# A change to a kernel

A Trainium2 kernel in Tile for eight cores. Each change is traced through the code before it is run; then its result is given, and at the end why.

## The inputs

From the reference program:

~~~python
kernel_name = 'mk_conv_preact_d2_conv_nhwc96_ab3936'
~~~

The reference program's inputs, by name, type and shape, before any split over the cores:

~~~text
x: bfloat16 [16, 64, 64, 96]
L0_conv_W1: bfloat16 [384, 96]
L0_conv_b1: bfloat16 [384]
L0_conv_W2: bfloat16 [96, 384]
L0_conv_b2: bfloat16 [96]
L0_conv_coef: bfloat16 [384, 3]
L1_conv_W_in: bfloat16 [384, 96]
L1_conv_conv_w: bfloat16 [192, 3]
L1_conv_conv_b: bfloat16 [192]
L1_conv_W_x: bfloat16 [38, 192]
L1_conv_W_dt: bfloat16 [192, 6]
L1_conv_b_dt: bfloat16 [192]
L1_conv_A_log: bfloat16 [192, 16]
L1_conv_D: bfloat16 [192]
L1_conv_W_out: bfloat16 [96, 192]
~~~

## The kernel

This version passes the check below. Parts that the changes do not touch are left out, as marked.

~~~python
import numpy as np
import concourse.bass as bass
import concourse.tile as tile
from concourse import mybir
BF = mybir.dt.bfloat16
F32 = mybir.dt.float32
AF = mybir.ActivationFunctionType
OP = mybir.AluOpType
H = W = 64
C = 96
L = H * W
HID = 384
NH, NW = 97, 98
NWH = NW // 2
DI, NS, DTR = 192, 16, 6
KP = 512
NCH = L // (2 * KP)
WCOL = L // 2 + 4
def input_shard_spec():
    return {"x": (("core_a", "core_b", "hbm"), None, None, None)}
def _up(n):
    k = np.arange(-32, 33)
    a = 2 * np.pi * (np.arange(n)[:, None] / n - np.arange(64)[None, :] / 64)
    return np.cos(a[:, :, None] * k).sum(-1) / 64
def _down(n):
    k = np.arange(-32, 33)
    r = np.where(np.abs(k) == 32, 0.5, 1.0)
    a = 2 * np.pi * (np.arange(64)[:, None] / 64 - np.arange(n)[None, :] / n)
    return (np.cos(a[:, :, None] * k) * r).sum(-1) / n
def _tables():
    cols, parts = {}, []
    def put(name, a):
        t = np.zeros((128, a.shape[1]), np.float32)
        t[: a.shape[0]] = a
        cols[name] = (sum(p.shape[1] for p in parts), a.shape[1])
        parts.append(t)
# ... lines 37 to 49 left out
def kernel(tc, ins, outs):
    nc = tc.nc
    V, S, G, PE, SP = nc.vector, nc.scalar, nc.gpsimd, nc.tensor, nc.sync
# ... lines 53 to 57 left out
    with ExitStack() as es:
        const = es.enter_context(tc.sbuf_pool(name="const", bufs=1))
        big = es.enter_context(tc.sbuf_pool(name="big", bufs=1))
        wk = es.enter_context(tc.sbuf_pool(name="wk", bufs=2))
        ps = es.enter_context(tc.psum_pool(name="ps", bufs=1))
        dram = es.enter_context(tc.tile_pool(name="dram", bufs=1, space=bass.MemoryType.DRAM))
        nbuf = {"A": 2, "B": 2, "Y": 2, "M": 2}
        def bank(tag, name="bk"):
            return ps.tile([128, 512], F32, name=name + tag, tag=tag, bufs=nbuf[tag])
        class Cyc:
            def __init__(self, tags):
                self.tags, self.i = tags, 0
            def __call__(self):
                self.i += 1
                return bank(self.tags[self.i % len(self.tags)])
        xws = {}
        def load_x(b):
            t = big.tile([64, 64, C], BF, name="xw%d" % b, tag="Y")
            for q in range(4):
                SP.dma_start(out=t[:, q * 16 : (q + 1) * 16, :], in_=ins["x"][b, q * 16 : (q + 1) * 16].rearrange("h w c -> w h c"))
            xws[b] = t
        load_x(0)
        tb = const.tile([128, tab.shape[1]], BF, name="tb")
        G.dma_start(out=tb[:], in_=tabd[:, :])
        gmt = const.tile([C, C], F32, name="gmt")
        SP.dma_start(out=gmt[:], in_=gmd[:, :])
        def T(name):
            o, n = cols[name]
            return tb[:, o : o + n]
        ident = T("ident")
        raw = big.tile([128, 2, WCOL], BF, name="raw", tag="dl1_1")
        rawf = raw[:].rearrange("p a b -> p (a b)")
        used = [0]
        def ld(parts, dims, src, eng=None, p0=0):
            n = int(np.prod(dims))
            v = rawf[p0 : p0 + parts, used[0] : used[0] + n]
            used[0] += n
            if len(dims) > 1:
                v = v.rearrange("p (a b) -> p a b", b=dims[-1])
            (eng or SP).dma_start(out=v, in_=src)
            return v
        def tmp(parts, dims):
            n = int(np.prod(dims))
            v = rawf[0:parts, used[0] : used[0] + n]
            used[0] += n
            return v.rearrange("p (a b) -> p a b", b=dims[-1]) if len(dims) > 1 else v
# ... lines 104 to 107 left out
        b1r = const.tile([C + 1, HID], BF, name="b1r")
        S.dma_start(out=b1r[C : C + 1, :], in_=ins["L0_conv_b1"][None, :])
# ... lines 110 to 115 left out
        def ldvec(name, src, n):
            t = const.tile([128, 2, n], BF, name=name + "b")
            SP.dma_start(out=t[:, 0, :], in_=src[0:128])
            SP.dma_start(out=t[0:64, 1, :], in_=src[128:192])
            SP.dma_start(out=t[64:128, 1, :], in_=src[128:192])
            f = const.tile([128, 2, n], F32, name=name)
            V.tensor_copy(f[:], t[:])
            return f
        convb = ldvec("convb", ins["L1_conv_conv_b"][:, None], 1)
        bdt = ldvec("bdt", ins["L1_conv_b_dt"][:, None], 1)
        Dv = ldvec("Dv", ins["L1_conv_D"][:, None], 1)
        Al = ldvec("Al", ins["L1_conv_A_log"], NS)
        cyc = Cyc(["M", "A", "M", "A", "A", "B"])
        def tr(out, in_, n_in, scale=None):
            t = cyc()
            f = in_.shape[-1]
            PE.matmul(t[0:f, 0:n_in], in_, ident[0:n_in, 0:n_in], start=True, stop=True)
            V.tensor_copy(out, t[0:f, 0:n_in])
        coff = const.tile([128, 3, 3], F32, name="coff")
        V.tensor_copy(coff[:], coef[:])
        b1f = const.tile([128, 3], F32, name="b1f")
        V.tensor_copy(b1f[:], b1c[:])
        b2f = const.tile([C, 1], F32, name="b2f")
        V.tensor_copy(b2f[:], b2c[:])
        w1T = const.tile([C, HID], BF, name="w1T")
        w2T = tmp(128, [3, C])
        w2c1 = tmp(128, [3, C])
        w2c2 = const.tile([128, 3, C], BF, name="w2c2")
        for t in range(3):
            tr(w1T[:, t * 128 : (t + 1) * 128], W1[:, t, :], 128)
            tr(w2T[:, t, :], W2[:, t * 128 : (t + 1) * 128], C)
            V.tensor_scalar(w2c1[:, t, :], w2T[:, t, :], coff[:, t, 1:2], None, OP.mult)
            V.tensor_scalar(w2c2[:, t, :], w2T[:, t, :], coff[:, t, 2:3], None, OP.mult)
        v0 = const.tile([128, 3], BF, name="v0")
        v0f = const.tile([128, 3], F32, name="v0f")
        V.tensor_tensor(v0f[:], coff[:, :, 1], b1f[:], OP.mult)
        V.tensor_tensor(v0[:], v0f[:], coff[:, :, 0], OP.add)
        pm = cyc()
        for t in range(3):
            PE.matmul(pm[0:C, 0:C], W1[:, t, :], w2c1[:, t, :], start=(t == 0), stop=(t == 2))
        Mt = const.tile([C, C], BF, name="Mt")
# ... lines 157 to 160 left out
        cst0 = const.tile([C, 1], F32, name="cst0")
        V.tensor_tensor(cst0[:], pm[0:C, 0:1], b2f[:], OP.add)
        mhalf = const.tile([C, 1], F32, name="mhalf")
        V.memset(mhalf[:], -0.5)
        def group_norm(st, b, tag):
            mv = wk.tile([C, 2], F32, name="mv")
            V.bn_aggr(mv[:], st[:])
            m2 = wk.tile([C, 2], F32, name="m2")
            V.tensor_copy(m2[:, 0:1], mv[:, 0:1])
            V.scalar_tensor_tensor(m2[:, 1:2], mv[:, 0:1], mv[:, 0:1], mv[:, 1:2], OP.mult, OP.add)
            yield
            pg = bank("M")
            PE.matmul(pg[0:C, 0:2], gmt[:], m2[:], start=True, stop=True)
            g = wk.tile([C, 2], F32, name="gg")
            S.copy(g[:], pg[0:C, 0:2])
            yield
            va = wk.tile([C, 2], F32, name="va")
            V.tensor_tensor(va[:, 0:1], g[:, 0:1], g[:, 0:1], OP.mult)
            V.tensor_tensor(va[:, 1:2], g[:, 1:2], va[:, 0:1], OP.subtract)
            ad = big.tile([C, 2], F32, name="ad%s%d" % (tag, b))
            V.tensor_scalar(va[:, 0:1], va[:, 1:2], 1e-5, None, OP.add)
            yield
            G.tensor_tensor(ad[:, 0:1], va[:, 0:1], mhalf[:], OP.pow)
            yield
            V.scalar_tensor_tensor(ad[:, 1:2], g[:, 0:1], -1.0, ad[:, 0:1], OP.mult, OP.mult)
            return ad
        x1s, xns = {}, {}
        def evac(i, out, in_):
            if i % 2 == 0:
                S.copy(out, in_)
            else:
                V.tensor_copy(out, in_)
        zts = []
        for i in range(2):
            z = big.tile([C + 1, 5 * NH], BF, name="zt%d" % i)
            G.memset(z[C : C + 1, :], 1.0)
            zts.append(z)
        def stage0(b, bk, both_ev):
            ev = (lambda i, o, n: evac(i, o, n)) if both_ev else (lambda i, o, n: S.copy(o, n))
            xT = big.tile([C, L], BF, name="xT", tag="xT")
            xwT = big.tile([64, C, H], BF, name="xwT%d" % b, tag="xP")
            st = wk.tile([C, 8, 6], F32, name="st")
            for q in range(8):
                if b not in xws:
                    load_x(b)
                xw = xws[b]
# ... lines 207 to 209 left out
                for h in range(8):
                    PE.matmul(t[0:C, h * 64 : (h + 1) * 64], xw[:, q * 8 + h, :], ident[0:64, 0:64], start=True, stop=True)
                ev(q, xT[:, q * 512 : (q + 1) * 512], t[0:C, :])
                yield
                V.bn_stats(st[:, q, :], xT[:, q * 512 : (q + 1) * 512])
            Y = big.tile([128, NWH, C], BF, name="Y", tag="Y")
            uw = T("uw")
            for c0 in range(0, C, 10):
                n = min(10, C - c0)
                t = bk()
                for c in range(c0, c0 + n):
# ... lines 221 to 223 left out
                yield
            ad = yield from group_norm(st, b, "g")
            w1s = big.tile([C + 1, HID], BF, name="w1s%d" % b)
            V.tensor_scalar(w1s[0:C, :], w1T[:], ad[:, 0:1], None, OP.mult)
            db = wk.tile([C, 1], BF, name="db")
            V.tensor_copy(db[:], ad[:, 1:2])
# ... lines 230 to 233 left out
            Ms = big.tile([C, C], BF, name="Ms%d" % b)
            V.tensor_scalar(Ms[:], Mt[:], ad[:, 0:1], None, OP.mult)
            t = bk()
            PE.matmul(t[0:C, 0:1], Mt[:], db[:], start=True, stop=True)
            cst = big.tile([C, 1], F32, name="cst%d" % b)
            V.tensor_tensor(cst[:], t[0:C, 0:1], cst0[:], OP.add)
            yield
            P = big.tile([NH, C, NW], BF, name="P", tag="xP")
# ... lines 242 to 244 left out
            def up(j):
                hf, i0 = jobs[j]
                n = min(5, NWH - i0)
                t = bk()
                for i in range(n):
                    PE.matmul(t[0:C, i * NH : (i + 1) * NH], Y[:, i0 + i, :], uh[hf], start=True, stop=True)
                Z = zts[j % 2]
                ev(1, Z[0:C, 0 : n * NH], t[0:C, 0 : n * NH])
            def one(j):
                n = min(5, NWH - jobs[j][1])
                sqs[j] = sq = wk.tile([128, 3, 5 * NH], BF, name="sq")
                for ht in range(3):
                    t = bk()
                    PE.matmul(t[:, 0 : n * NH], w1s[:, ht * 128 : (ht + 1) * 128], zts[j % 2][:, 0 : n * NH], start=True, stop=True)
                    S.activation(sq[:, ht, 0 : n * NH], t[:, 0 : n * NH], AF.Square)
                    yield
            def two(j):
                hf, i0 = jobs[j]
                n = min(5, NWH - i0)
                sq = sqs.pop(j)
                t = bk()
                for i in range(n):
                    for ht in range(3):
                        PE.matmul(t[0:NH, i * C : (i + 1) * C], sq[:, ht, i * NH : (i + 1) * NH], w2c2[:, ht, :], start=(ht == 0), stop=(ht == 2))
                w0 = hf * NWH + i0
                ev(1, P[:, :, w0 : w0 + n], t[0:NH, 0 : n * C].rearrange("p (w c) -> p c w", c=C))
# ... lines 271 to 279 left out
            R = big.tile([NW, H, C], BF, name="R", tag="Y")
# ... lines 281 to 287 left out
            x1 = big.tile([C, L + 8], BF, name="x1_%d" % b)
            st = wk.tile([C, 8, 6], F32, name="st")
# ... lines 290 to 302 left out
            xn = big.tile([C, L + 2], BF, name="xn", tag="xT")
# ... lines 304 to 316 left out
        cwf = const.tile([96, 2, 3], F32, name="cwf")
        V.tensor_copy(cwf[:], cw[:])
        WcT = const.tile([C, 3, 320], BF, name="WcT")
        WzT = const.tile([C, 320], BF, name="WzT")
        for w in (WcT[:, :, 128:192], WcT[:, :, 256:320], WzT[:, 128:192], WzT[:, 256:320]):
            G.memset(w, 0.0)
        def w2(w, ph):
            return w[:, 192 - 64 * ph : 320 - 64 * ph]
        def trw(w, t, in_):
            if t == 0:
                tr(w[:, 0:96], in_, 96)
            else:
                x_ = cyc()
                PE.matmul(x_[0:96, 0:96], in_, ident[0:96, 0:96], start=True, stop=True)
                V.tensor_copy(w[:, 96:128], x_[0:96, 0:32])
                V.tensor_copy(w[:, 192:256], x_[0:96, 32:96])
        for t in range(2):
            for k in range(3):
                wsc = wk.tile([96, C], BF, name="wsc")
# ... lines 336 to 341 left out
        def both(out, lhs_of, rhs):
            n = rhs.shape[-1]
            t = cyc()
            PE.matmul(t[:, 0:n], lhs_of(0, 128), rhs, start=True, stop=True)
            V.tensor_copy(out[:, 0, :], t[:, 0:n])
            t = cyc()
            PE.matmul(t[0:64, 0:n], lhs_of(128, 192), rhs, start=True, stop=True)
            PE.matmul(t[64:128, 0:n], lhs_of(128, 192), rhs, start=True, stop=True)
            V.tensor_copy(out[:, 1, :], t[:, 0:n])
        Wd = const.tile([128, 2, 320], BF, name="Wd")
# ... lines 352 to 354 left out
        def phases(src, n, name):
            t = const.tile([128, 2, n], BF, name=name)
            V.memset(t[:], 0.0)
            for ph in range(2):
                r = slice(64 * ph, 64 * ph + 64)
                V.tensor_copy(t[r, ph, :], src[r, 1, :])
            return t
        WdP = phases(Wd, 320, "WdP")
        WxT = const.tile([128, 2, 38], BF, name="WxT")
        both(WxT, lambda a, b: Wx[:, a:b], ident[0:38, 0:38])
        WoT = const.tile([128, 2, C], BF, name="WoT")
        both(WoT, lambda a, b: Wout[:, a:b], ident[0:C, 0:C])
        WoP = phases(WoT, C, "WoP")
        WB = const.tile([128, 2, 128], BF, name="WB")
        WC = const.tile([128, 2, 128], BF, name="WC")
# ... lines 370 to 372 left out
        WBP, WCP = phases(WB, 128, "WBP"), phases(WC, 128, "WCP")
        Ae = const.tile([128, 2, NS], F32, name="Ae")
        S.activation(Ae[:], Al[:], AF.Exp)
        Aneg = const.tile([128, 2, NS], BF, name="Aneg")
        V.tensor_scalar(Aneg[:], Ae[:], -1.0, None, OP.mult)
        selA = const.tile([128, 128, NS], BF, name="selA")
        V.tensor_tensor(selA[:], ident[:, :, None].to_broadcast([128, 128, NS]), Aneg[:, 0, None, :].to_broadcast([128, 128, NS]), OP.mult)
        two_i = wk.tile([128, 64], BF, name="two_i", bufs=1)
        V.tensor_tensor(two_i[:], ident[:, 0:64], ident[:, 64:128], OP.add)
        selP = const.tile([128, 64, NS], BF, name="selP")
        V.tensor_tensor(selP[:], two_i[:, :, None].to_broadcast([128, 64, NS]), Aneg[:, 1, None, :].to_broadcast([128, 64, NS]), OP.mult)
        Ag = const.tile([128, 24], BF, name="Ag")
        SP.dma_start(out=Ag[:], in_=ins["L1_conv_A_log"].rearrange("(g d) n -> (d n) g", d=8))
        Agf = const.tile([128, 24], F32, name="Agf")
        S.activation(Agf[:], Ag[:], AF.Exp)
        Acol = const.tile([128, 24], F32, name="Acol")
        V.tensor_scalar(Acol[:], Agf[:], -1.0, None, OP.mult)
        dD = const.tile([128, 2, 128], BF, name="dD")
        for h in range(2):
            V.tensor_scalar(dD[:, h, :], ident, Dv[:, h, 0:1], None, OP.mult)
        for _ in s0:
            pass
        mam = {}
        chain = [None]
        manual = [False]
        ublast = [None]
        def prelude(b, bk, bk3):
            xn = xns[b]
            a1 = {n: big.tile([128, 2, WCOL], BF, name=n + "1_%d" % b) for n in ("xc", "dl")}
            a2 = {n: big.tile([128, WCOL], BF, name=n + "2_%d" % b) for n in ("xc", "dl")}
            mam[b] = (a1, a2)
            for n in ("xc", "dl"):
                V.memset(a1[n][:, :, 0:2], 0.0)
                V.memset(a2[n][:, 0:2], 0.0)
            def off(ph, c):
                return (c * KP + 1) if ph == 0 else (c * KP + 2)
            def mv(ph, c, k):
                s = 2 * c * KP + ph + k
                return xn[:, s : s + 2 * KP - 1 : 2]
            def grouped(acts, mm):
                if manual[0]:
                    for f in acts:
                        f()
                    return
                after = mm
                with tc.high_priority():
                    for f in acts:
                        a_ = f()
                        if after is mm:
                            tc.add_manual_dep(a_.ins, mm.ins.name, mybir.DependencyInfo(mybir.DependencyClass.Sync, mybir.DependencyReason.DATA), reason="one table load")
                            after = chain[0]
                        if after is not None:
                            tc.add_manual_dep(a_.ins, after.ins.name, mybir.DependencyInfo(mybir.DependencyClass.NoSync, mybir.DependencyReason.DATA), reason="one table load")
                        after = a_
                chain[0] = after
            def act(dst, src, fn, bias):
                return lambda: S.activation(dst, src, fn, **({"bias": bias} if bias is not None else {}))
            def acts_of(n, fn, c, t, t2, bias):
                r = []
                for ph in range(2):
                    o = off(ph, c)
                    r.append(act(a1[n][:, ph, o : o + KP], t[ph][:, :], fn, bias[:, 0, :] if bias is not None else None))
                for ph in range(2):
                    o = off(ph, c)
                    q = slice(64 * ph, 64 * ph + 64)
                    r.append(act(a2[n][q, o : o + KP], t2[q, :], fn, bias[q, 1, :] if bias is not None else None))
                return r
            def silu(n, wts, bias, c):
                k_ = len(wts)
                t = []
                for ph in range(2):
                    t.append(bk())
                    for i, (w, k) in enumerate(wts):
                        PE.matmul(t[ph][:, :], w[:, 0:128], mv(ph, c, k), start=(i == 0), stop=(i == k_ - 1))
                    yield "hold"
                t2 = bk3()
                for i, (w, k) in enumerate(wts):
                    for ph in range(2):
                        mm = PE.matmul(t2[:, :], w2(w, ph), mv(ph, c, k), start=(i == 0 and ph == 0), stop=(i == k_ - 1 and ph == 1))
                grouped(acts_of(n, AF.Silu, c, t, t2, bias), mm)
                yield "cool"
            def wrap(n):
                V.tensor_copy(a1[n][:, 0, L // 2 + 1 : L // 2 + 2], a1[n][:, 0, 1:2])
                V.tensor_copy(a2[n][0:64, L // 2 + 1 : L // 2 + 2], a2[n][0:64, 1:2])
            def xc(c):
                yield from silu("xc", [(WcT[:, k, :], k) for k in range(3)], convb, c)
                if c == 0:
                    wrap("xc")
            def z(c):
                yield from silu("z", [(WzT[:, :], 2)], None, c)
                if c == 0:
                    wrap("z")
            def dl(c):
                t = []
                for ph in range(2):
                    t.append(bk())
                    o = off(ph, c)
                    PE.matmul(t[ph][:, :], Wd[:, 0, 0:128], a1["xc"][:, ph, o : o + KP], start=True, stop=False)
                    PE.matmul(t[ph][:, :], WdP[:, ph, 0:128], a2["xc"][:, c * KP + 1 + ph : c * KP + 1 + ph + KP], start=False, stop=True)
                    yield "hold"
                t2 = bk3()
                for ph in range(2):
                    o = off(ph, c)
                    PE.matmul(t2[:, :], w2(Wd[:, 0, :], ph), a1["xc"][:, ph, o : o + KP], start=(ph == 0), stop=False)
                    mm = PE.matmul(t2[:, :], w2(WdP[:, ph, :], ph), a2["xc"][:, c * KP + 1 + ph : c * KP + 1 + ph + KP], start=False, stop=(ph == 1))
                grouped(acts_of("dl", AF.Softplus, c, t, t2, bdt), mm)
                yield "cool"
                if c == 0:
                    wrap("dl")
            return {"xc": xc, "dl": dl, "z": z}
        dir2s = [big.tile([128, KP], BF, name="dir2_%d" % i) for i in range(2)]
        for t in dir2s:
            G.memset(t[64:128, :], 0.0)
        hcs = {b: big.tile([128, 24], F32, name="hc%d" % b) for b in range(2)}
        preps = {}
        usl, uul = slice(2, KP + 2), slice(1, KP + 1)
        def spans(c):
            k0 = c * KP
            return k0, slice(k0 + 2, k0 + 2 + KP), slice(k0 + 1, k0 + 1 + KP)
        def prep(b, c):
            a1, a2 = mam[b]
            k0, sh, un = spans(c)
            def bc(Wt, WtP, ph, sl):
                t = bank("M")
                PE.matmul(t[:, :], Wt[:, 0, :], a1["xc"][:, ph, sl], start=True, stop=False)
                PE.matmul(t[:, :], WtP[:, ph, :], a2["xc"][:, sl], start=False, stop=True)
                return t
            u1 = wk.tile([128, 2, KP + 2], BF, name="u1")
            u2 = wk.tile([128, KP + 2], BF, name="u2")
            sl = slice(k0, k0 + KP + 2)
            V.tensor_tensor(u1[:, 0, :], a1["dl"][:, 0, sl], a1["xc"][:, 0, sl], OP.mult)
            V.tensor_tensor(u1[:, 1, 1 : KP + 1], a1["dl"][:, 1, sh], a1["xc"][:, 1, sh], OP.mult)
            yield
            Bt = wk.tile([128, 2, KP], BF, name="Bt")
            Ct = wk.tile([128, 2, KP], BF, name="Ct")
            S.copy(Bt[:, 0, :], bc(WB, WBP, 0, un)[:, :])
            yield
            S.copy(Bt[:, 1, :], bc(WB, WBP, 1, sh)[:, :])
            V.tensor_tensor(u2[:], a2["dl"][:, sl], a2["xc"][:, sl], OP.mult)
            yield
            S.copy(Ct[:, 0, :], bc(WC, WCP, 0, sh)[:, :])
            yield
            S.copy(Ct[:, 1, :], bc(WC, WCP, 1, sh)[:, :])
            dp1 = wk.tile([128, KP], BF, name="dp1")
            V.tensor_tensor(dp1[:], a1["dl"][:, 0, un], a1["dl"][:, 1, sh], OP.add)
            yield
            cb = wk.tile([128, KP], BF, name="cb", bufs=1)
            V.tensor_tensor(cb[:], Ct[:, 0, :], bc(WB, WBP, 0, sh)[:, :], OP.mult)
            if c == NCH - 1:
                V.memset(Ct[:, 0, KP - 1 : KP], 0.0)
            dp2 = wk.tile([128, KP], BF, name="dp2")
            S.copy(dp2[0:64, :], a2["dl"][0:64, un])
            S.copy(dp2[64:128, :], a2["dl"][64:128, sh])
            yield
            pS = bank("M")
            PE.matmul(pS[:, :], T("eighth"), cb[:], start=True, stop=True)
            dir1 = wk.tile([128, KP], BF, name="dir1", bufs=1)
            dir2 = dir2s[c % 2]
            V.tensor_tensor(dir1[:], u1[:, 0, usl], pS[:, :], OP.mult)
            V.tensor_tensor(dir2[0:64, :], u2[0:64, usl], pS[0:64, :], OP.mult)
            preps[b, c] = (u1, u2, dp1, dp2, Bt, Ct, dir1, dir2)
            yield
        groups = [(b, c, g) for b in range(2) for c in range(NCH) for g in range(24)]
        NG = len(groups)
        gs = {}
        ygs = {}
        def at(i):
            b, c, gg = groups[i]
            a1, a2 = mam[b]
            k0, sh, un = spans(c)
            u1, u2, dp1, dp2, Bt, Ct, dir1, dir2 = preps[b, c]
            o = {"b": b, "c": c, "gg": gg, "Bt": Bt, "Ct": Ct}
            if gg < 16:
                r = slice(8 * gg, 8 * gg + 8)
                o["lS"] = selA[:, r].rearrange("p d n -> p (d n)")
                o["mS"] = dp1
                o["u"] = [(u1[r, :, 1 : KP + 1], 2)]
                o["d"] = [(a1["dl"][r, :, sh], 2)]
            else:
                g = gg - 16
                r, r2 = slice(8 * g, 8 * g + 8), slice(64 + 8 * g, 72 + 8 * g)
                o["lS"], o["mS"] = selP[:, r].rearrange("p d n -> p (d n)"), dp2
                o["u"] = [(u2[r, uul], 1), (u2[r2, usl], 1)]
                o["d"] = [(a2["dl"][r, sh], 1), (a2["dl"][r2, sh], 1)]
            return o
        def bcast(t, parts):
            for k, (src, n) in enumerate(parts):
                if n == 2:
                    for ph in range(2):
                        d = SP.dma_start(out=t[:, ph, :], in_=src[:, None, ph, :].to_broadcast([8, 16, KP]))
                else:
                    d = SP.dma_start(out=t[:, k, :], in_=src[:, None, :].to_broadcast([8, 16, KP]))
            return d
        def f_loadd(i):
            o = gs[i] = at(i)
            o["db"] = wk.tile([128, 2, KP], BF, name="dbc", bufs=3)
            bcast(o["db"], o["d"])
        def f_loadu(i):
            o = gs[i]
            o["ub"] = wk.tile([128, 2, KP], BF, name="ub", bufs=3)
            ublast[0] = bcast(o["ub"], o["u"])
        def f_exp(i):
            o = gs[i]
            t = o["tS"] = bank("A")
            PE.matmul(t[:, :], o["lS"], o["mS"][:], start=True, stop=True)
            ab = wk.tile([128, 2, KP], BF, name="ab", bufs=3)
            S.activation(ab[:], o["db"][:], AF.Exp, scale=Acol[:, o["gg"] : o["gg"] + 1])
            o["aE"], o["aO"] = ab[:, 0, :], ab[:, 1, :]
        def f_expS(i):
            o = gs[i]
            o["aS"] = wk.tile([128, KP], F32, name="aS")
            S.activation(o["aS"][:], o.pop("tS")[:, :], AF.Exp)
        def f_bb(i):
            o = gs[i]
            o["bb"] = wk.tile([128, 2, KP], BF, name="bb")
            V.tensor_tensor(o["bb"][:], o["ub"][:], o["Bt"][:], OP.mult)
        def f_m(i):
            o = gs[i]
            o["m"] = wk.tile([128, KP], BF, name="m", bufs=1)
            V.tensor_tensor(o["m"][:], o["aO"], o["bb"][:, 0, :], OP.mult)
        def f_pB(i):
            o = gs[i]
            o["pB"] = bank("B")
            PE.matmul(o["pB"][:, :], ident, o["bb"][:, 1, :], start=True, stop=False)
            PE.matmul(o["pB"][:, :], ident, o["m"][:], start=False, stop=True)
        def f_scan(i):
            o = gs[i]
            o["hh"] = wk.tile([128, KP], BF, name="hh")
            hc = hcs[o["b"]]
            gg = o["gg"]
            V.tensor_tensor_scan(o["hh"][:], o["aS"][:], o["pB"][:, :], 0.0 if o["c"] == 0 else hc[:, gg : gg + 1], OP.mult, OP.add)
        def f_q1(i):
            o = gs[i]
            gg = o["gg"]
            if o["c"] < NCH - 1:
                G.tensor_copy(hcs[o["b"]][:, gg : gg + 1], o["hh"][:, KP - 1 : KP])
            o["q1"] = wk.tile([128, KP], BF, name="q1")
            G.tensor_tensor(o["q1"][:], o["Ct"][:, 1, :], o["hh"][:], OP.mult)
        def f_ca(i):
            o = gs[i]
            o["ca"] = wk.tile([128, KP], BF, name="ca")
            G.tensor_tensor(o["ca"][:], o["Ct"][:, 0, :], o["aE"], OP.mult)
        def f_q0(i):
            o = gs[i]
            o["q0"] = wk.tile([128, KP], BF, name="q0")
            V.tensor_tensor(o["q0"][:], o["ca"][:], o["hh"][:], OP.mult)
        pYs = {}
        def f_y(i):
            o = gs.pop(i)
            b, c, gg = groups[i]
            a1, a2 = mam[b]
            k0, sh, un = spans(c)
            dir1, dir2 = preps[b, c][6:8]
            if gg == 0:
                pY = pYs[b, c, 0] = [bank("Y"), bank("Y")]
                PE.matmul(pY[0][:, :], dD[:, 0, :], a1["xc"][:, 0, sh], start=True, stop=False, skip_group_check=True)
                PE.matmul(pY[0][:, :], ident, dir1[:], start=False, stop=False, skip_group_check=True)
                PE.matmul(pY[1][:, :], dD[:, 0, :], a1["xc"][:, 1, sh], start=True, stop=False, skip_group_check=True)
            elif gg == 16:
                pY = pYs[b, c, 1] = [bank("Y")]
                PE.matmul(pY[0][:, :], dD[:, 1, :], a2["xc"][:, sh], start=True, stop=False, skip_group_check=True)
                PE.matmul(pY[0][:, :], ident, dir2[:], start=False, stop=False, skip_group_check=True)
            if gg < 16:
                yE, yO = pYs[b, c, 0]
                iE = iO = gg
            else:
                yE = yO = pYs[b, c, 1][0]
                iE, iO = gg - 16, gg - 8
            last = gg in (15, 23)
            PE.matmul(yE[:, :], s8[:, 120 - 8 * iE : 248 - 8 * iE], o["q0"][:], start=False, stop=last and gg == 15, skip_group_check=True)
            PE.matmul(yO[:, :], s8[:, 120 - 8 * iO : 248 - 8 * iO], o["q1"][:], start=False, stop=last, skip_group_check=True)
        def gate(b, c, part):
            a1, a2 = mam[b]
            k0, sh, un = spans(c)
            pY = pYs.pop((b, c, part))
            if part == 0:
                yg1 = wk.tile([128, 2, KP], BF, name="yg1", bufs=1)
                for ph in range(2):
                    V.tensor_tensor(yg1[:, ph, :], pY[ph][:, :], a1["z"][:, ph, sh], OP.mult)
                ygs[b, c] = [yg1]
            else:
                yg2 = wk.tile([128, KP], BF, name="yg2", bufs=1)
                V.tensor_tensor(yg2[:], pY[0][:, :], a2["z"][:, sh], OP.mult)
                ygs[b, c].append(yg2)
        def proj(b, c):
            x1 = x1s[b]
            k0, sh, un = spans(c)
            yg1, yg2 = ygs.pop((b, c))
            ob = wk.tile([128, 8, C], BF, name="ob", bufs=1)
            obv = ob[:].rearrange("p (q two) c -> p q two c", two=2)
            for ph in (1, 0):
                t = bank("M")
                for q in range(4):
                    o = t[:, q * C : (q + 1) * C]
                    x0 = 2 * k0 + 2 + 2 * q - ph
                    PE.matmul(o, yg1[:, ph, q::4], WoT[:, 0, :], start=True, stop=False)
                    PE.matmul(o, yg2[:, q::4], WoP[:, ph, :], start=False, stop=False)
                    PE.matmul(o, x1[:, x0 : x0 + 1017 : 8], ident[0:C, 0:C], start=False, stop=True)
                S.copy(obv[:, :, 1 - ph, :], t[:, 0 : 4 * C].rearrange("p (q c) -> p q c", c=C))
                yield
            gather(b, c, ob)
            yield
        out_flat = outs[0].rearrange("(r two) h w c -> r two (h w c)", two=2)
        stores = []
        def gather(b, c, ob):
# ... lines 678 to 680 left out
            if final:
                every = big.tile([128, 8, n], BF, name="every", tag="xP")
                pat = "R p f -> S p R f"
                slot = lambda r: every[:, r, :]
            else:
                every = dram.tile([8, 128, n], BF, name="every%d_%d" % (b, c))
# ... lines 687 to 692 left out
            def store(r):
                if c < NCH - 1:
                    d = SP.dma_start(out=out_flat[r, b, t0 * C : (t0 + 2 * KP) * C].rearrange("(p f) -> p f", p=128), in_=slot(r))
                else:
                    d = SP.dma_start(out=out_flat[r, b, t0 * C : t0 * C + 127 * n].rearrange("(p f) -> p f", p=127), in_=slot(r)[0:127])
                    SP.dma_start(out=out_flat[r : r + 1, b, t0 * C + 127 * n : L * C], in_=slot(r)[127:128, 0 : 7 * C])
                    SP.dma_start(out=out_flat[r : r + 1, b, 0:C], in_=slot(r)[127:128, 7 * C : n])
                tc.add_manual_dep(d.ins, ublast[0].ins.name, mybir.DependencyInfo(mybir.DependencyClass.NoSync, mybir.DependencyReason.DATA), reason="spread the stores")
            def last():
                SP.dma_start(out=out_flat[:, b, t0 * C : t0 * C + 127 * n].rearrange("r (p f) -> p r f", p=127), in_=every[0:127])
                S.dma_start(out=out_flat[:, b, t0 * C + 127 * n : L * C][None], in_=every[127:128, :, 0 : 7 * C])
                S.dma_start(out=out_flat[:, b, 0:C][None], in_=every[127:128, :, 7 * C : n])
            if final:
                last()
            else:
                stores.append([5])
                for r in range(8):
                    stores.extend([(store, r), [1]])
        def step_store():
            if stores:
                if isinstance(stores[0], list):
                    stores[0][0] -= 1
                    if stores[0][0] == 0:
                        stores.pop(0)
                else:
                    f, r = stores.pop(0)
                    f(r)
        tags3 = lambda: bank("A")
        def run(gen):
            for _ in gen:
                pass
        def zalloc(b):
            a1, a2 = mam[b]
            a1["z"] = big.tile([128, 2, WCOL], BF, name="z1_%d" % b, tag="z1")
            a2["z"] = big.tile([128, WCOL], BF, name="z2_%d" % b, tag="z2")
        mk = prelude(0, wide, wide)
        for n in ("xc", "dl"):
            for c in range(NCH):
                run(mk[n](c))
        zalloc(0)
        for c in range(NCH):
            run(mk["z"](c))
        run(prep(0, 0))
        mk1 = {}
        def first():
            yield from stage0(1, narrow, False)
            mk1.update(prelude(1, narrow, tags3))
            for n, c in (("xc", 0), ("xc", 1), ("xc", 2), ("dl", 0), ("dl", 1)):
                yield from mk1[n](c)
            yield from prep(1, 0)
        def second():
            yield from mk1["xc"](3)
            yield from mk1["dl"](2)
            yield from prep(1, 1)
            zalloc(1)
            yield from mk1["z"](0)
            yield from mk1["z"](1)
            yield from mk1["dl"](3)
        urgent = []
        for c in range(1, NCH):
            urgent.append((24 * c - 16, lambda c=c: prep(0, c)))
        urgent.append((NG // 2 + 30, lambda: mk1["z"](2)))
        urgent.append((NG // 2 + 34, lambda: prep(1, 2)))
        urgent.append((NG // 2 + 50, lambda: mk1["z"](3)))
        urgent.append((NG // 2 + 58, lambda: prep(1, 3)))
        NP = 8 + 10 + 7 + 20 * 5 + 12 + 8 + 7 + 15 + 7
        bg = [first(), NP, 0]
        active = []
        held = [None]
        cool = [0]
        def one_step(gen):
            try:
                r = next(gen)
                held[0] = gen if r == "hold" else None
                if r == "cool":
                    cool[0] = 2
                return True
            except StopIteration:
                held[0] = None
                return False
        def fillers(i):
            budget = 1
            if i == NG // 2:
                assert bg[0] is None, "the second batch is late"
                bg[:] = [second(), 32, 0]
            for s_, g in [u for u in urgent if u[0] <= i]:
                urgent.remove((s_, g))
                active.append(g())
            if i < NG // 2:
                want = bg[1] * (i + 1) / 80
            else:
                want = 2 * (i - NG // 2)
            if cool[0] > 1:
                cool[0] -= 1
                return
            if active and (held[0] is None or held[0] is active[0]):
                if not one_step(active[0]):
                    active.pop(0)
            if cool[0]:
                cool[0] -= 1
                return
            while bg[0] is not None and bg[2] < want and not cool[0] and (held[0] is None or held[0] is bg[0]):
                bg[2] += 1
                if not one_step(bg[0]):
                    bg[0] = None
        ET = mybir.EngineType
        manual[0] = True
        ok = lambda i: 0 <= i < NG
        with tc.manual_schedule(engines={ET.PE, ET.Activation, ET.DVE, ET.Pool}):
            for i in range(-5, NG + 3):
                if ok(i + 5):
                    f_loadd(i + 5)
                if ok(i + 4):
                    f_loadu(i + 4)
                if ok(i + 3):
                    f_exp(i + 3)
                if ok(i):
                    f_scan(i)
                if ok(i + 2):
                    f_expS(i + 2)
                p = i - 2
                if ok(p) and groups[p][2] in (15, 23):
                    b, c, gg = groups[p]
                    gate(b, c, 0 if gg == 15 else 1)
                    if gg == 23:
                        active.insert(0 if held[0] is None else 1, proj(b, c))
                if ok(i):
                    f_q1(i)
                if ok(i + 1):
                    f_m(i + 1)
                    f_ca(i + 1)
                if i >= 0:
                    fillers(i)
                if ok(i + 1):
                    f_pB(i + 1)
                if ok(i - 1):
                    f_y(i - 1)
                if ok(i + 2):
                    f_bb(i + 2)
                if ok(i):
                    f_q0(i)
                step_store()
            while active:
                if not one_step(active[0]):
                    active.pop(0)
        while stores:
            step_store()
~~~

## The check

Each version is built for the chip and then run in the instruction-level simulator with its race detector on. The run must end, and the outputs must be finite and agree with the reference within bounds. A version can fail by a data race, a semaphore race, a deadlock, NaN or inf, wrong values, a read of memory that it has not written, or a refusal by the build. The simulator fills memory that was never written with NaN and refuses most reads of bytes that still belong to an earlier tile. Tile gives a tile its slot at its first write; tiles of one tag take their slots in the order in which the code first writes them, while other ready work may be reordered; a deadlock over slots is found when the kernel is built.

## Change 1, to the kernel above

~~~diff
--- before.py
+++ after.py
@@ -168,20 +168,20 @@
             m2 = wk.tile([C, 2], F32, name="m2")
             V.tensor_copy(m2[:, 0:1], mv[:, 0:1])
             V.scalar_tensor_tensor(m2[:, 1:2], mv[:, 0:1], mv[:, 0:1], mv[:, 1:2], OP.mult, OP.add)
-            yield
+            yield 0.1
             pg = bank("M")
             PE.matmul(pg[0:C, 0:2], gmt[:], m2[:], start=True, stop=True)
             g = wk.tile([C, 2], F32, name="gg")
             S.copy(g[:], pg[0:C, 0:2])
-            yield
+            yield 0.1
             va = wk.tile([C, 2], F32, name="va")
             V.tensor_tensor(va[:, 0:1], g[:, 0:1], g[:, 0:1], OP.mult)
             V.tensor_tensor(va[:, 1:2], g[:, 1:2], va[:, 0:1], OP.subtract)
             ad = big.tile([C, 2], F32, name="ad%s%d" % (tag, b))
             V.tensor_scalar(va[:, 0:1], va[:, 1:2], 1e-5, None, OP.add)
-            yield
+            yield 0.1
             G.tensor_tensor(ad[:, 0:1], va[:, 0:1], mhalf[:], OP.pow)
-            yield
+            yield 0.1
             V.scalar_tensor_tensor(ad[:, 1:2], g[:, 0:1], -1.0, ad[:, 0:1], OP.mult, OP.mult)
             return ad
         x1s, xns = {}, {}
@@ -210,7 +210,7 @@
                 for h in range(8):
                     PE.matmul(t[0:C, h * 64 : (h + 1) * 64], xw[:, q * 8 + h, :], ident[0:64, 0:64], start=True, stop=True)
                 ev(q, xT[:, q * 512 : (q + 1) * 512], t[0:C, :])
-                yield
+                yield 0.48 if q % 2 else 1.85
                 V.bn_stats(st[:, q, :], xT[:, q * 512 : (q + 1) * 512])
             Y = big.tile([128, NWH, C], BF, name="Y", tag="Y")
             uw = T("uw")
@@ -387,9 +387,12 @@
         S.activation(Agf[:], Ag[:], AF.Exp)
         Acol = const.tile([128, 24], F32, name="Acol")
         V.tensor_scalar(Acol[:], Agf[:], -1.0, None, OP.mult)
-        dD = const.tile([128, 2, 128], BF, name="dD")
-        for h in range(2):
-            V.tensor_scalar(dD[:, h, :], ident, Dv[:, h, 0:1], None, OP.mult)
+        dD = const.tile([128, 3, 128], BF, name="dD")
+        V.memset(dD[:, 1:3], 0.0)
+        V.tensor_scalar(dD[:, 0, :], ident, Dv[:, 0, 0:1], None, OP.mult)
+        for ph in range(2):
+            r = slice(64 * ph, 64 * ph + 64)
+            V.tensor_scalar(dD[r, 1 + ph, :], ident[r, :], Dv[r, 1, 0:1], None, OP.mult)
         for _ in s0:
             pass
         mam = {}
@@ -432,10 +435,13 @@
                 for ph in range(2):
                     o = off(ph, c)
                     r.append(act(a1[n][:, ph, o : o + KP], t[ph][:, :], fn, bias[:, 0, :] if bias is not None else None))
+                if n != "z":
+                    r.append(act(a2[n][:, c * KP + 1 : (c + 1) * KP + 1], t2[:, :], fn, bias[:, 1, :]))
+                    return r
                 for ph in range(2):
                     o = off(ph, c)
                     q = slice(64 * ph, 64 * ph + 64)
-                    r.append(act(a2[n][q, o : o + KP], t2[q, :], fn, bias[q, 1, :] if bias is not None else None))
+                    r.append(act(a2[n][q, o : o + KP], t2[q, :], fn, None))
                 return r
             def silu(n, wts, bias, c):
                 k_ = len(wts)
@@ -453,7 +459,8 @@
                 yield "cool"
             def wrap(n):
                 V.tensor_copy(a1[n][:, 0, L // 2 + 1 : L // 2 + 2], a1[n][:, 0, 1:2])
-                V.tensor_copy(a2[n][0:64, L // 2 + 1 : L // 2 + 2], a2[n][0:64, 1:2])
+                rows = slice(0, 64 if n == "z" else 128)
+                V.tensor_copy(a2[n][rows, L // 2 + 1 : L // 2 + 2], a2[n][rows, 1:2])
             def xc(c):
                 yield from silu("xc", [(WcT[:, k, :], k) for k in range(3)], convb, c)
                 if c == 0:
@@ -468,13 +475,13 @@
                     t.append(bk())
                     o = off(ph, c)
                     PE.matmul(t[ph][:, :], Wd[:, 0, 0:128], a1["xc"][:, ph, o : o + KP], start=True, stop=False)
-                    PE.matmul(t[ph][:, :], WdP[:, ph, 0:128], a2["xc"][:, c * KP + 1 + ph : c * KP + 1 + ph + KP], start=False, stop=True)
+                    PE.matmul(t[ph][:, :], WdP[:, ph, 0:128], a2["xc"][:, c * KP + 1 : c * KP + 1 + KP], start=False, stop=True)
                     yield "hold"
                 t2 = bk3()
                 for ph in range(2):
                     o = off(ph, c)
                     PE.matmul(t2[:, :], w2(Wd[:, 0, :], ph), a1["xc"][:, ph, o : o + KP], start=(ph == 0), stop=False)
-                    mm = PE.matmul(t2[:, :], w2(WdP[:, ph, :], ph), a2["xc"][:, c * KP + 1 + ph : c * KP + 1 + ph + KP], start=False, stop=(ph == 1))
+                    mm = PE.matmul(t2[:, :], w2(WdP[:, ph, :], ph), a2["xc"][:, c * KP + 1 : c * KP + 1 + KP], start=False, stop=(ph == 1))
                 grouped(acts_of("dl", AF.Softplus, c, t, t2, bdt), mm)
                 yield "cool"
                 if c == 0:
@@ -495,7 +502,7 @@
             def bc(Wt, WtP, ph, sl):
                 t = bank("M")
                 PE.matmul(t[:, :], Wt[:, 0, :], a1["xc"][:, ph, sl], start=True, stop=False)
-                PE.matmul(t[:, :], WtP[:, ph, :], a2["xc"][:, sl], start=False, stop=True)
+                PE.matmul(t[:, :], WtP[:, ph, :], a2["xc"][:, un if ph == 1 else sl], start=False, stop=True)
                 return t
             u1 = wk.tile([128, 2, KP + 2], BF, name="u1")
             u2 = wk.tile([128, KP + 2], BF, name="u2")
@@ -520,9 +527,6 @@
             V.tensor_tensor(cb[:], Ct[:, 0, :], bc(WB, WBP, 0, sh)[:, :], OP.mult)
             if c == NCH - 1:
                 V.memset(Ct[:, 0, KP - 1 : KP], 0.0)
-            dp2 = wk.tile([128, KP], BF, name="dp2")
-            S.copy(dp2[0:64, :], a2["dl"][0:64, un])
-            S.copy(dp2[64:128, :], a2["dl"][64:128, sh])
             yield
             pS = bank("M")
             PE.matmul(pS[:, :], T("eighth"), cb[:], start=True, stop=True)
@@ -530,7 +534,7 @@
             dir2 = dir2s[c % 2]
             V.tensor_tensor(dir1[:], u1[:, 0, usl], pS[:, :], OP.mult)
             V.tensor_tensor(dir2[0:64, :], u2[0:64, usl], pS[0:64, :], OP.mult)
-            preps[b, c] = (u1, u2, dp1, dp2, Bt, Ct, dir1, dir2)
+            preps[b, c] = (u1, u2, dp1, Bt, Ct, dir1, dir2)
             yield
         groups = [(b, c, g) for b in range(2) for c in range(NCH) for g in range(24)]
         NG = len(groups)
@@ -540,20 +544,20 @@
             b, c, gg = groups[i]
             a1, a2 = mam[b]
             k0, sh, un = spans(c)
-            u1, u2, dp1, dp2, Bt, Ct, dir1, dir2 = preps[b, c]
+            u1, u2, dp1, Bt, Ct, dir1, dir2 = preps[b, c]
             o = {"b": b, "c": c, "gg": gg, "Bt": Bt, "Ct": Ct}
             if gg < 16:
                 r = slice(8 * gg, 8 * gg + 8)
                 o["lS"] = selA[:, r].rearrange("p d n -> p (d n)")
-                o["mS"] = dp1
+                o["mS"] = dp1[:]
                 o["u"] = [(u1[r, :, 1 : KP + 1], 2)]
                 o["d"] = [(a1["dl"][r, :, sh], 2)]
             else:
                 g = gg - 16
                 r, r2 = slice(8 * g, 8 * g + 8), slice(64 + 8 * g, 72 + 8 * g)
-                o["lS"], o["mS"] = selP[:, r].rearrange("p d n -> p (d n)"), dp2
-                o["u"] = [(u2[r, uul], 1), (u2[r2, usl], 1)]
-                o["d"] = [(a2["dl"][r, sh], 1), (a2["dl"][r2, sh], 1)]
+                o["lS"], o["mS"] = selP[:, r].rearrange("p d n -> p (d n)"), a2["dl"][:, un]
+                o["u"] = [(u2[r, uul], 1), (u2[r2, uul], 1)]
+                o["d"] = [(a2["dl"][r, sh], 1), (a2["dl"][r2, un], 1)]
             return o
         def bcast(t, parts):
             for k, (src, n) in enumerate(parts):
@@ -574,7 +578,7 @@
         def f_exp(i):
             o = gs[i]
             t = o["tS"] = bank("A")
-            PE.matmul(t[:, :], o["lS"], o["mS"][:], start=True, stop=True)
+            PE.matmul(t[:, :], o["lS"], o["mS"], start=True, stop=True)
             ab = wk.tile([128, 2, KP], BF, name="ab", bufs=3)
             S.activation(ab[:], o["db"][:], AF.Exp, scale=Acol[:, o["gg"] : o["gg"] + 1])
             o["aE"], o["aO"] = ab[:, 0, :], ab[:, 1, :]
@@ -622,7 +626,7 @@
             b, c, gg = groups[i]
             a1, a2 = mam[b]
             k0, sh, un = spans(c)
-            dir1, dir2 = preps[b, c][6:8]
+            dir1, dir2 = preps[b, c][5:7]
             if gg == 0:
                 pY = pYs[b, c, 0] = [bank("Y"), bank("Y")]
                 PE.matmul(pY[0][:, :], dD[:, 0, :], a1["xc"][:, 0, sh], start=True, stop=False, skip_group_check=True)
@@ -631,6 +635,7 @@
             elif gg == 16:
                 pY = pYs[b, c, 1] = [bank("Y")]
                 PE.matmul(pY[0][:, :], dD[:, 1, :], a2["xc"][:, sh], start=True, stop=False, skip_group_check=True)
+                PE.matmul(pY[0][:, :], dD[:, 2, :], a2["xc"][:, un], start=False, stop=False, skip_group_check=True)
                 PE.matmul(pY[0][:, :], ident, dir2[:], start=False, stop=False, skip_group_check=True)
             if gg < 16:
                 yE, yO = pYs[b, c, 0]
@@ -740,61 +745,63 @@
             for n, c in (("xc", 0), ("xc", 1), ("xc", 2), ("dl", 0), ("dl", 1)):
                 yield from mk1[n](c)
             yield from prep(1, 0)
-        def second():
             yield from mk1["xc"](3)
             yield from mk1["dl"](2)
-            yield from prep(1, 1)
+        def second():
             zalloc(1)
             yield from mk1["z"](0)
             yield from mk1["z"](1)
+            yield from prep(1, 1)
             yield from mk1["dl"](3)
         urgent = []
         for c in range(1, NCH):
-            urgent.append((24 * c - 16, lambda c=c: prep(0, c)))
-        urgent.append((NG // 2 + 30, lambda: mk1["z"](2)))
-        urgent.append((NG // 2 + 34, lambda: prep(1, 2)))
-        urgent.append((NG // 2 + 50, lambda: mk1["z"](3)))
-        urgent.append((NG // 2 + 58, lambda: prep(1, 3)))
-        NP = 8 + 10 + 7 + 20 * 5 + 12 + 8 + 7 + 15 + 7
-        bg = [first(), NP, 0]
+            urgent.append((24 * c - 21, lambda c=c: prep(0, c)))
+        H2 = NG // 2
+        urgent.append((H2 + 24, lambda: mk1["z"](2)))
+        urgent.append((H2 + 30, lambda: prep(1, 2)))
+        urgent.append((H2 + 46, lambda: mk1["z"](3)))
+        urgent.append((H2 + 54, lambda: prep(1, 3)))
+        bg = [first()]
         active = []
         held = [None]
-        cool = [0]
+        credit = [0.0]
         def one_step(gen):
             try:
                 r = next(gen)
-                held[0] = gen if r == "hold" else None
-                if r == "cool":
-                    cool[0] = 2
-                return True
             except StopIteration:
                 held[0] = None
                 return False
+            held[0] = gen if r == "hold" else None
+            credit[0] -= r if isinstance(r, float) else {"hold": 0.05, "cool": 4.2, None: 0.46}[r]
+            return True
         def fillers(i):
-            budget = 1
-            if i == NG // 2:
-                assert bg[0] is None, "the second batch is late"
-                bg[:] = [second(), 32, 0]
+            if i == H2:
+                bg.append(second())
+            if bg[0] is None and len(bg) > 1:
+                bg.pop(0)
             for s_, g in [u for u in urgent if u[0] <= i]:
                 urgent.remove((s_, g))
                 active.append(g())
-            if i < NG // 2:
-                want = bg[1] * (i + 1) / 80
-            else:
-                want = 2 * (i - NG // 2)
-            if cool[0] > 1:
-                cool[0] -= 1
-                return
-            if active and (held[0] is None or held[0] is active[0]):
-                if not one_step(active[0]):
-                    active.pop(0)
-            if cool[0]:
-                cool[0] -= 1
-                return
-            while bg[0] is not None and bg[2] < want and not cool[0] and (held[0] is None or held[0] is bg[0]):
-                bg[2] += 1
-                if not one_step(bg[0]):
-                    bg[0] = None
+            credit[0] = min(credit[0] + (RATE if i < H2 else (1.25 if i < H2 + 20 else 0.9)), 2.0)
+            first_ = True
+            while credit[0] > 0 and (active or bg[0] is not None):
+                if held[0] is not None:
+                    gen = held[0]
+                elif active:
+                    gen = active[0]
+                else:
+                    gen = bg[0]
+                    if gen is None:
+                        break
+                first_ = False
+                if not one_step(gen):
+                    if gen is bg[0]:
+                        bg[0] = None
+                    else:
+                        active.remove(gen)
+                elif held[0] is not None:
+                    break
+        RATE = 1.35
         ET = mybir.EngineType
         manual[0] = True
         ok = lambda i: 0 <= i < NG
@@ -808,14 +815,12 @@
                     f_exp(i + 3)
                 if ok(i):
                     f_scan(i)
-                if ok(i + 2):
-                    f_expS(i + 2)
                 p = i - 2
                 if ok(p) and groups[p][2] in (15, 23):
                     b, c, gg = groups[p]
                     gate(b, c, 0 if gg == 15 else 1)
                     if gg == 23:
-                        active.insert(0 if held[0] is None else 1, proj(b, c))
+                        active.insert(0, proj(b, c))
                 if ok(i):
                     f_q1(i)
                 if ok(i + 1):
@@ -823,6 +828,8 @@
                     f_ca(i + 1)
                 if i >= 0:
                     fillers(i)
+                if ok(i + 2):
+                    f_expS(i + 2)
                 if ok(i + 1):
                     f_pB(i + 1)
                 if ok(i - 1):
~~~

### Trace

1. The hunks in order.
- `group_norm` and `stage0`: yields now carry floats (0.1, 0.48, 1.85).
- `dD` grows to [128, 3, 128], with slots 1 and 2 zeroed and half filled.
- `acts_of`: for `xc` and `dl`, one activation writes `a2` over all 128 rows at `c * KP + 1`; `z` keeps the split.
- `wrap`: 128 rows for `xc` and `dl`, 64 for `z`.
- `dl`: both phases read `a2["xc"]` at `c * KP + 1`.
- `bc`: phase 1 reads `a2` at `un`.
- `prep`, `at`, `f_exp`, `f_y`: `dp2` is gone, `mS` becomes an access pattern, the `preps` indices move to 5:7, and one more `dD` matmul enters the Y group.
- `first`/`second`, `urgent`, `one_step`, `fillers`: filler work is paced by a float credit.
- Main loop: `f_expS(i + 2)` moves from before `fillers(i)` to after it; `proj` is always inserted at index 0.

2. Layout of `a2`. Let e[k] and o[k] be the two phases. The new activation puts e[k] in rows 0-63 and o[k] in rows 64-127, both at column k+1. Previously o[k] was at k+2. Does each reader follow? In `dl`, `WdP[:, 1]` is nonzero only in rows 64-127 and reads column `c*KP+1`, so it gets o[c*KP], matching `a1["xc"][:, 1, c*KP+2]`. In `bc`, phase 1 uses `un` for `a2` and `sh` for `a1`: o[k] in both. Phase 0 with `sh` gets e[k+1] in rows 0-63, and zero weight on the other half. These agree.

3. Does the zero-weighted half ever hold unwritten bytes? For c=3, `sh` ends at column 2049. Rows 64-127 there are no longer written by the activation, whose last column is 2048. `wrap` now copies `a2[n][rows, 1:2]` to 2049 with `rows` 0:128. Column 0 is covered by `V.memset(a2[n][:, 0:2], 0.0)`. Written and finite.

4. `u2` spans columns k0 to k0+513 in both halves. Column k0+513 now needs chunk c+1 in rows 64-127; rows 0-63 needed it already. `prep(1, 0)` follows `xc` 0-2 and `dl` 0-1; `prep(1, 1)` follows `dl(2)`, now at the end of `first`. `(u2[r2, uul], 1)` gives o[k] at k+1, and the matching `a2["dl"][r2, un]` agrees. `dir2` still uses rows 0-63 at `usl`, e[k+1].

5. `a2["dl"][:, un]` replaces `dp2`: `dp2` held e[k] in rows 0-63 and o[k] in rows 64-127, and the direct slice holds the same. It is [128, 512] bf16, a legal moving operand. `o["mS"] = dp1[:]` matches the dropped `[:]` in `f_exp`. The tuple is `(u1, u2, dp1, Bt, Ct, dir1, dir2)`, so `[5:7]` is `dir1, dir2`.

6. `dD`: slot 1 is filled for rows 0-63 and slot 2 for rows 64-127, the rest zeroed by the memset. Slot 1 with `sh` gives e[k+1], slot 2 with `un` gives o[k]; together they equal the old product. The added matmul has `start=False`, after the `start=True` matmul of the same columns, so it accumulates on set bits, as the Trainium skill's PSUM page describes. `z` stays shifted and `gate` reads it at `sh`, which fits.

7. Credit dictionary: `"hold"`, `"cool"`, `None` and floats are covered. A hold breaks the loop, so a silu spreads over three loop trips. At i=96, `second` enters; z(0) of batch 1 holds at 96 and 97 and writes at 98 at the earliest, after `gate(0, 3, 1)` at i=97, the last reader of the old `z2`. The exact pace of `first` depends on yields in left-out parts of `stage0`, so it is not judged.

8. A held generator and `proj`: with `held[0]` set, `gen = held[0]` is taken even when `proj` was inserted at 0, and `active.remove(gen)` removes by identity. Order within a held group is kept.

9. The move of `f_expS`. Bank tag A has two slots: `nbuf = {"A": 2, "B": 2, "Y": 2, "M": 2}`. `f_exp` takes one: `t = o["tS"] = bank("A")`. Its reader is `S.activation(o["aS"][:], o.pop("tS")[:, :], AF.Exp)` in `f_expS`. The fillers of batch 1 also take one: `tags3 = lambda: bank("A")`, passed in `prelude(1, narrow, tags3)`, used as `t2 = bk3()`. How many A tiles are live when a filler asks?

10. Before the change, at trip i: `f_exp(i + 3)` writes tS(i+3), then `f_expS(i + 2)` reads tS(i+2), then `fillers(i)` writes `t2`. The slot wanted is that of tS(i+2), whose read stands earlier in the ScalarE stream. It frees without help from `t2`.

11. After the change, take a middle trip, i=70, supposing `mk1["xc"](0)` reaches its third step there. tS(72) was written at trip 69 by `f_exp(72)`. tS(73) is written at trip 70 by `f_exp(73)`. `f_expS(71)` ran at the end of trip 69; `f_expS(72)` has not been issued. Both A slots are held, by tS(72) and tS(73). `fillers(70)` now issues the first matmul into `t2`, the third A tile. It needs the slot of tS(72), hence completion of `f_expS(72)`.

12. Where does `f_expS(72)` stand on ScalarE? `grouped` with `manual[0]` true runs `for f in acts: f()`, so ScalarE receives the two `a1` activations, then the `a2` activation that reads `t2[:, :]`, and only after `fillers` returns, `f_expS(72)`. The Trainium skill states ScalarE's queue is strict FIFO. So: the `t2` matmul waits for `f_expS(72)`; `f_expS(72)` stands behind the `a2` activation; that activation waits for the `t2` matmul. A cycle.

13. Can reordering break it? The loop is inside `tc.manual_schedule(engines={ET.PE, ET.Activation, ET.DVE, ET.Pool})`, which names both PE and Activation, so the written order on both is the order kept. `grouped` dropping its priorities and manual edges in this mode fits that. Could another trip escape? Every silu or `dl` of `mk1` runs its third step in some `fillers(i)` with i from 0 to roughly 160; with NG = 192, `ok(i + 2)` and `ok(i + 3)` hold there, so two tS tiles are always outstanding. Batch 0's `mk` uses `wide` before the loop and is unaffected.

14. Weighing. The layout change of `a2` is consistent, including the wrap column, and the pacing shows no printed fault. The slot cycle on tag A arises at the first `mk1["xc"](0)` third step, whichever trip it falls on, and does not depend on timing. The forecast is a deadlock over the A slots, to be found when the kernel is built.

Verdict before the run: it deadlocks (chance of passing: 4 in 100).

### Result

The version deadlocked.

~~~text
concourse.bass_interp.DeadlockException: Deadlock detected!
Tile bkA_5319 (needed by I-5320, InstMatmult from kernel.py::457) is waiting for a slot of tag 'A' of pool 'ps' (bufs=2); all of that tag's slots are held by bkA_5272, bkA_5306.
Tile dbc_5378 (needed by I-5379, InstDMACopy from kernel.py::568) is waiting for a slot of tag 'dbc' (without tag= or offset=, a tile's tag is its name) of pool 'wk' (bufs=3); all of that tag's slots are held by dbc_5266, dbc_5300, dbc_5341.
Tile ub_5381 (needed by I-5382, InstDMACopy from kernel.py::568) is waiting for a slot of tag 'ub' (without tag= or offset=, a tile's tag is its name) of pool 'wk' (bufs=3); all of that tag's slots are held by ub_5269, ub_5303, ub_5344.
If the tiles on a line above must be live at the same time, raise bufs= for their tag or give some of them another tag.
Core 0, ins I-5321, InstMatmult from kernel.py::457 deadlocked waiting for instruction I-5320, InstMatmult from kernel.py::457 to start in instruction I-5321
Core 0, ins I-5322, InstMatmult from kernel.py::457 deadlocked waiting for instruction I-5321, InstMatmult from kernel.py::457 to start in instruction I-5322
Core 0, ins I-5328, InstActivation from kernel.py::432 deadlocked waiting for instruction I-5325, InstMatmult from kernel.py::457 to complete in instruction I-5328
Core 0, ins I-5330, InstActivation from kernel.py::588 deadlocked waiting for instruction I-5328, InstActivation from kernel.py::432 to start in instruction I-5330
Core 0, ins I-5332, InstMatmult from kernel.py::600 deadlocked waiting for instruction I-5325, InstMatmult from kernel.py::457 to start in instruction I-5332
Core 0, ins I-5333, InstMatmult from kernel.py::601 deadlocked waiting for instruction I-5332, InstMatmult from kernel.py::600 to start in instruction I-5333
Core 0, ins I-5334, InstMatmult from kernel.py::647 deadlocked waiting for instruction I-5333, InstMatmult from /opt
~~~

## Trying a fix

Steps 11 and 12 found it: bkA_5319, wanted by I-5320, is t2; bkA_5272 and bkA_5306 are the two tS tiles; I-5330 (line 588) is f_expS behind activation I-5328. The read must precede fillers; reassigning t2 would only crowd other tags.

~~~diff
--- before.py
+++ after.py
@@ -827,8 +827,8 @@
                     f_m(i + 1)
                     f_ca(i + 1)
+                if ok(i + 2):
+                    f_expS(i + 2)
                 if i >= 0:
                     fillers(i)
-                if ok(i + 2):
-                    f_expS(i + 2)
                 if ok(i + 1):
                     f_pB(i + 1)
~~~

With f_expS(i + 2) ahead of fillers(i), the older A slot is released by a read that precedes every filler activation. The aS slot it needs belongs to f_scan(i), already issued. The remaining risk is the credit pacing: prep(1, 0) must exist by trip 91, and left-out yields of stage0 enter that count. A rough count puts it near trip 82. The a2 layout checks out, so a pass is likely. Chance of passing: 85 in 100.

The patched version passed the check.

The run confirms that the reorder removes the deadlock, and outputs agree; it was not run on a chip. The patch cures the fault and gives up one part of the change: filler activations written before `f_expS(i + 2)`. "The read must precede fillers" is too strong: calling `f_exp(i + 3)` after `fillers(i)` would also leave one tS bank live there, untried. "Reassigning t2 would only crowd other tags" is not shown either: the last reader of tag B written before `fillers(i)` is `f_scan(i)`, and `f_pB(i + 1)` comes after it, so the printed code leaves both B slots free to pass to `t2`; this too is untried, and it rests on what the left-out `narrow` takes. The "near trip 82" count guesses at left-out `stage0` yields; no run shows it.

## Why change 1 failed

The code decides it. A tag's slot passes on only when the last use of its tile, here by a reader, completes, and under `tc.manual_schedule` PE and Activation keep their written order. That reader may therefore not be written behind an instruction that waits for the new tile. `nbuf` gives tag A two slots. Before the change, `f_expS(i + 2)` stood before `fillers(i)`, which protected these lines.

On a chip. The build stops while the instructions are being ordered, so no program exists and nothing reaches a chip.

The trace in hindsight. The forecast was right. Steps 9 to 13 decided it, and they hold.

Trip 70 in step 11 was an explicit supposition, and the message names no trip. Step 7 left the pace to left-out `stage0` lines; the cycle does not depend on it. The patched version's pass settles, for the check, the doubts of steps 2 to 8, whose lines it keeps.

To carry over. When a consumer is moved past a call that may take a slot of the same tag under a fixed engine order, count the live tiles of that tag at the call, and check that no reader which must free a slot is written behind an instruction that waits for the new tile.
